# Two mixture-of-experts layers with shared path, token mixing and gated recurrent output

A Trainium2 kernel in Tile, and a series of changes to it. Each change is traced through the code, then its result is given.

The kernel splits fp32 matmul operands into a high and a low float32r part with `split`, and `mm3` sums three TensorE products of the parts in PSUM. In the routed stage `take` gathers 128 rows per block through `blk_t`, `turn_x` transposes and splits them, and `r_up`, `turn_h` and `r_down` run the expert chosen by `blk_e` and store to `o_d`. Blocks 0 to 63 always run in the main loop, while blocks 64 to 70 run in pairs, 70 alone, under `tc.If` in `maybe`, each body but the last also turning the rows of the next pair. Later stages run the remaining expert layers and a gated recurrence. Pools with a fixed number of slots per tag hold all tiles, and a slot passes on only when every access to its old tile is done.

## The inputs

The reference program's inputs, by name, type and shape:

~~~text
x: float32 [32, 128, 512]
cond_1024: float32 [32, 512]
itok_BxS_2_50255: int32 [32, 128]
L0_cond_router_w: float32 [8, 512]
L0_cond_router_t_w: float32 [8, 512]
L0_cond_router_bias: float32 [8]
L0_cond_sw1: float32 [1024, 512]
L0_cond_sw3: float32 [1024, 512]
L0_cond_sw2: float32 [512, 1024]
L0_cond_rw1: float32 [8, 256, 512]
L0_cond_rw2: float32 [8, 512, 256]
L0_ffn_Wp1: float32 [512, 128]
L0_ffn_bp1: float32 [128]
L0_ffn_Wp2: float32 [128, 8]
L0_ffn_bp2: float32 [8]
L0_ffn_W1: float32 [8, 512, 1024]
L0_ffn_b1: float32 [8, 1024]
L0_ffn_W2: float32 [8, 1024, 512]
L0_ffn_b2: float32 [8, 512]
L0_ffn_Wo: float32 [512, 512]
L0_ffn_bo: float32 [512]
L1_cond_time_maa_k: float32 [512]
L1_cond_time_maa_r: float32 [512]
L1_cond_w_recept: float32 [512, 512]
L1_cond_w_key: float32 [16, 512, 1024]
L1_cond_w_value: float32 [16, 1024, 512]
L1_ffn_wf: float32 [512, 512]
L1_ffn_uf: float32 [512, 512]
L1_ffn_bf: float32 [512]
L1_ffn_wi: float32 [512, 512]
L1_ffn_ui: float32 [512, 512]
L1_ffn_bi: float32 [512]
L1_ffn_wc: float32 [512, 512]
L1_ffn_uc: float32 [512, 512]
L1_ffn_bc: float32 [512]
L1_ffn_wo: float32 [512, 512]
L1_ffn_uo: float32 [512, 512]
L1_ffn_bo: float32 [512]
L1_ffn_in_c: float32 [512]
~~~

## The kernel

This version passes the check below. Parts that the changes do not touch are left out, as marked.

~~~python
from contextlib import ExitStack, contextmanager, nullcontext
import concourse.bass as bass
import concourse.tile as tile
from concourse import mybir
from concourse._compat import with_exitstack
from concourse.masks import make_identity, make_upper_triangular
F32 = mybir.dt.float32
I32 = mybir.dt.int32
U32 = mybir.dt.uint32
FR = mybir.dt.float32r
BF = mybir.dt.bfloat16
F16 = mybir.dt.float16
AF = mybir.ActivationFunctionType
ALU = mybir.AluOpType
AX = mybir.AxisListType
PSUM = bass.MemoryType.PSUM
DRAM = bass.MemoryType.DRAM
P = 128
D = 512
KD = D // P
NB = 32
N = NB * P
GB = 4
NG = NB // GB
GT = GB * P
E0 = 8
E1 = 16
CAP = N // E1
NSLOT = E1 * CAP
F1 = 1024
KF = F1 // P
HR = 256
WROW = KD * D + KD
RCOL = KD * HR
NBLK = (2 * N + E0 * (P - 1)) // P
NFULL = 2 * N // P
EPS = 1e-9
PARTS = (NB - 2 * GB, 2 * GB)
BIAS = {"W1a": 0, "W1b": 1, "W2a": 2}
SKIP = 1 << 16
LINE, SHIFT, RIGHT = 512 // 4, 64 // 4, 480 // 4
@with_exitstack
def tile_kernel(ctx: ExitStack, tc: tile.TileContext, a: dict, out: bass.AP):
    nc = tc.nc
    def mm(ps, lhsT, rhs, start, stop):
        nc.tensor.matmul(ps, lhsT=lhsT, rhs=rhs, start=start, stop=stop)
    def shifted(pool, n, by=SHIFT, **kw):
        return pool.tile([P, n + (LINE if by == SHIFT else by)], FR, **kw)[:, by : by + n]
    def split(hi, lo, src):
        first = nc.scalar.copy(hi, src).ins
        done = nc.vector.tensor_tensor(lo, src, hi.bitcast(F32), ALU.subtract).ins
        last_split[:] = first, done
        return done
    last_split = []
    @contextmanager
    def behind(both):
        with tc.issue_after(both[0]), tc.issue_after(both[1]):
            yield
    def mm3(ps, left, right, kd, start=True, stop=True):
        last = 3 * kd - 1
        for k in range(kd):
            for n, (hl, hr) in enumerate(((0, 0), (0, 1), (1, 0))):
                done = nc.tensor.matmul(
                    ps, lhsT=left(hl, k), rhs=right(hr, k),
                    start=start and k + n == 0, stop=stop and 3 * k + n == last,
                )
        return done.ins
    dram = ctx.enter_context(tc.tile_pool(name="dram", bufs=1, space=DRAM))
    hid_d = [dram.tile([n, P, KD * P], F32, tag=f"hid{i}", name=f"hid_d{i}") for i, n in enumerate(PARTS)]
    xh_d = [dram.tile([n, P, KD * P], F32, tag=f"xh{i}", name=f"xh_d{i}") for i, n in enumerate(PARTS)]
    x1_d = dram.tile([NB, P, KD, P], F32, tag="x1", name="x1_d")
    zo_d = [dram.tile([P, KD, GT], F32, tag=f"zo{g}", name=f"zo_d{g}") for g in range(NG)]
    bias_d = dram.tile([E0 * P, 3 * KD], F32, tag="bias", name="bias_d")
    v_d = dram.tile([N, D], F32, tag="v", name="v_d")
    sh_d = dram.tile([(NG // 2 + 1) * GT, D], F32, tag="sh", name="sh_d")
    o_d = dram.tile([NBLK * P, D], F32, tag="o", name="o_d")
    xk_d = dram.tile([N, D], F32, tag="xk", name="xk_d")
    res_d = dram.tile([NSLOT + P, D], F32, tag="res", name="res_d")
    const = ctx.enter_context(tc.tile_pool(name="const", bufs=1))
    ident = const.tile([P, P], F32, name="ident")
    make_identity(nc, ident)
    def load(name, shape, pool=const, eng=nc.gpsimd):
        t = pool.tile(shape, F32, name=name + "_sb", tag=name)
        eng.dma_start(out=t, in_=a[name])
        return t
    def load_row(name, n, pool=const):
        t = pool.tile([P, n], F32, name=name + "_bc", tag=name)
        nc.gpsimd.dma_start(out=t, in_=a[name].partition_broadcast(P))
        return t
# ... lines 90 to 94 left out
    slot_t = const.tile([P, NSLOT // P], U32, name="slot_t")
    gat_i = const.tile([P, NB], U32, name="gat_i")
    idxw = const.tile([P, NB], U32, name="idxw")
    seq_i = const.tile([P, NB], I32, name="seq_i")
    s0_i = const.tile([P, NB], U32, name="s0_i")
    s1_i = const.tile([P, NB], U32, name="s1_i")
    g0 = const.tile([P, NB], F32, name="g0")
    g1 = const.tile([P, NB], F32, name="g1")
    blk_t = const.tile([P, NBLK], U32, name="blk_t")
    blk_e = const.tile([P, NBLK], I32, name="blk_e")
    used_i = const.tile([P, 1], I32, name="used_i")
    hl = const.tile([P, KD, NB], F32, name="hl")
    bo3 = const.tile([P, KD], F32, name="bo3")
    nc.vector.tensor_scalar(bo3, bo0, 0.3, None, ALU.mult)
    nc.gpsimd.iota(seq_i, pattern=[[1, NB]], base=0, channel_multiplier=0)
    iota_b = const.tile([P, NB], F32, name="iota_b")
    nc.vector.tensor_copy(iota_b, seq_i)
    part_i = const.tile([P, 1], I32, name="part_i")
    nc.gpsimd.iota(part_i, pattern=[[0, 1]], base=0, channel_multiplier=1)
    part_f = const.tile([P, 1], F32, name="part_f")
    nc.vector.tensor_copy(part_f, part_i)
    pad = const.tile([P, 416 // 4], F32, name="pad")
    nc.gpsimd.memset(pad, 0.0)
    sw_ = ctx.enter_context(ExitStack())
    with ExitStack() as sa:
        kw = dict(reuse_waits="tile")
        raw_p = sa.enter_context(tc.tile_pool(name="raw_p", bufs=6, **kw))
        xh = sa.enter_context(tc.tile_pool(name="xh", bufs=KD, **kw))
        sxg = sa.enter_context(ExitStack())
        xgp = sxg.enter_context(tc.tile_pool(name="xgp", bufs=3, **kw))
        def fetch(src, name):
            t = raw_p.tile([P, D], F32, tag="raw", name=name)
            nc.sync.dma_start(out=t, in_=src)
            return t
        NSW = KF * NG
        KEPT = KF * (NG // 2)
# ... lines 131 to 133 left out
        def fetch_sw(n, which=range(3)):
            if n < KEPT + KF:
                sw_raw.setdefault(n, {}).update(
                    {i: fetch(a["sw"][n % KF, i], f"swr_{n}_{i}") for i in which}
                )
        def split_sw(n, which=range(3)):
            if n >= KEPT:
                c = n % KF
                if n < KEPT + KF:
                    if c % 2 == 0:
                        kept_u[c // 2] = wh.tile([P, 2, 2, 2, KD, P], FR, tag="w", name=f"kept_u{c}")
                    if c % 4 == 0:
                        kept_d[c // 4] = dn_p.tile([P, 4, 2, D], FR, tag="d", name=f"kept_d{c}")
                sw_hl[n] = kept_u[c // 2][:, c % 2], kept_d[c // 4][:, c % 4]
            if n < KEPT + KF:
                if n not in sw_hl:
                    up = swu.tile([P, 2, 2, KD, P], FR, tag="u", name=f"swu_{n}")
                    sw_hl[n] = up, swd.tile([P, 2, D], FR, tag="d", name=f"swd_{n}")
# ... lines 152 to 158 left out
        def fetch_x(g):
            if g < NG:
                x_raw[g] = [fetch(a["x"][g][:, k, :], f"xraw_{g}_{k}") for k in range(KD)]
        def split_x(g):
            if g < NG:
                xhl[g] = []
                for k, raw in enumerate(x_raw.pop(g)):
                    t = xh.tile([P, 2, GT], FR, tag="x", name=f"xhl_{g}_{k}")
                    split(t[:, 0], t[:, 1], raw)
                    xhl[g].append(t)
        def shared(groups, pools, hook, done, mid=None, before_last=None, more=False):
            tp, ps_acc, ps_mm = pools
            acts, accs = {}, {}
            def up(n):
# ... lines 173 to 175 left out
                for w in range(2):
                    ps.append(ps_mm.tile([P, GT], F32, tag="mm", name=f"p{w}_{n}"))
# ... lines 178 to 180 left out
                sg = tp.tile([P, GT], F32, tag="sg", bufs=1, name=f"sg_{n}")
# ... lines 182 to 184 left out
                act = tp.tile([P, 2, GT], FR, tag="act", bufs=2, name=f"as_{n}")
# ... lines 186 to 188 left out
            def down(n):
                g, c = divmod(n, KF)
                if c == 0:
                    accs[g] = [ps_acc.tile([P, D], F32, tag="acc", name=f"acc_{g}_{j}") for j in range(GB)]
# ... lines 193 to 201 left out
            for n in range(first, last + 1):
# ... lines 203 to 213 left out
                if c == (KF - 2 if n < KEPT + KF else 3) and (g < groups[-1] or more):
                    fetch_x(g + 1)
            if before_last is not None:
                before_last()
            down(last)
        srw = sa.enter_context(ExitStack())
        with ExitStack() as s0:
            def take(i):
                if i < NBLK:
                    pool, tag = (xgp, "xg") if i < NFULL else (bx, "xgm")
                    xg[i] = pool.tile([P, D], F32, tag=tag, name=f"xg_{i}")
                    nc.gpsimd.indirect_dma_start(
                        out=xg[i], out_offset=None, in_=a["x_rows"],
                        in_offset=bass.IndirectOffsetOnAxis(ap=blk_t[:, i : i + 1], axis=0),
                    )
            def turn_x(i, pool, tag, bufs=2):
                if i < NBLK:
                    x = xg.pop(i)
                    pt = ps_x.tile([P, KD, P], F32, tag="t", name=f"ptx_{i}")
                    for k in range(KD):
                        nc.tensor.transpose(pt[:, k, :], x[:, bass.ts(k, P)], ident)
                    if tag != "xb":
                        xb[i] = pool.tile([P, 2, KD, P], FR, tag=tag, bufs=bufs, name=f"xb_{i}")
                    else:
                        x2 = shifted(pool, 2 * KD * P, tag=tag, bufs=bufs, name=f"xb_{i}")
                        xb[i] = x2.rearrange("p (h k q) -> p h k q", h=2, k=KD)
                    split(xb[i][:, 0], xb[i][:, 1], pt)
            xg, xb = {}, {}
            s1, ps_x, ps_u = ExitStack(), None, None
            swu = s0.enter_context(tc.tile_pool(name="swu", bufs=2, **kw))
            swd = s0.enter_context(tc.tile_pool(name="swd", bufs=2, **kw))
            srt = s0.enter_context(ExitStack())
            rt = srt.enter_context(tc.tile_pool(name="rt", bufs=1, side="right", **kw))
            tp = s0.enter_context(tc.tile_pool(name="tp0", bufs=1, **kw))
# ... lines 248 to 251 left out
            ps_acc = s0.enter_context(tc.tile_pool(name="ps_acc0", bufs=4, space=PSUM, **kw))
            s_mm = s0.enter_context(ExitStack())
            ps_mm = s_mm.enter_context(tc.tile_pool(name="ps_mm0", bufs=3, space=PSUM, side="right", **kw))
            ps_r = s_mm.enter_context(tc.tile_pool(name="ps_r0", bufs=1, space=PSUM, side="right", **kw))
            pools = (tp, ps_acc, ps_mm)
            def rtile(shape, name, dt=F32, tag=None):
                return rt.tile(shape, dt, name=name, tag=tag or name)
# ... lines 259 to 298 left out
            def seq_bias():
                ps = ps_r.tile([P, NB, E0], F32, tag="r", name="ps_tb")
# ... lines 301 to 311 left out
            def fetch_r(i):
                g, k = divmod(i, KD)
                if 0 < g < NG:
                    xrs[i] = fetch(a["x"][g][:, k, :], f"xr_{g}_{k}")
            def router(i):
# ... lines 317 to 319 left out
                else:
                    xk = rt.tile([P, 2, GT], FR, tag="xr", bufs=2, name=f"xrhl_{g}_{k}")
                    split(xk[:, 0], xk[:, 1], xrs.pop(i))
                if k == 0:
                    rps[g] = ps_r.tile([2 * E0, GT], F32, tag="r", name=f"rt_{g}")
# ... lines 325 to 328 left out
            def scores():
                ps = ps_r.tile([P, NB, 2 * E0], F32, tag="r", name="ps_z")
                for b in range(NB):
                    g, j = divmod(b, GB)
                    nc.tensor.transpose(ps[:, b, :], zt[:, g, bass.ts(j, P)], ident[: 2 * E0, : 2 * E0])
                nc.vector.tensor_tensor(z, ps[:, :, :E0], tbias, ALU.add)
                nc.vector.tensor_tensor(z, z, ps[:, :, E0:], ALU.add)
            def places(flags, n, pre):
                ps = ps_r.tile([P, NB, n], F32, tag="r", name=f"{pre}_all")
# ... lines 338 to 350 left out
                ps = ps_r.tile([P, NB, n], F32, tag="r", name=f"{pre}_in")
# ... lines 352 to 366 left out
            def invert(out, his, los, nblk, pre):
                yield
                ps = ps_r.tile([P, nblk], F32, tag="r", name=f"{pre}_inv")
                pairs = [(hi[:, b : b + 1], lo[:, b : b + 1], b) for hi, lo in zip(his, los) for b in range(NB)]
                for m, (hi, lo, b) in enumerate(pairs):
                    oq = rt.tile([P, P], F16, tag="oq", bufs=8, name=f"{pre}_oq_{m}")
                    nc.vector.tensor_scalar(oq, iota_h, lo, None, ALU.is_equal)
                    oi = rt.tile([P, nblk], F16, tag=f"{pre}_oi", bufs=8, name=f"{pre}_oi_{m}")
# ... lines 375 to 381 left out
            def choose():
# ... lines 383 to 415 left out
                nc.vector.tensor_reduce(first, before, AX.X, ALU.add)
                end = rtile([P, E0], "end")
                nc.vector.tensor_tensor(end, first, nblk, ALU.add)
                nc.vector.tensor_copy(used_i, end[:, E0 - 1 :])
                base = rtile([P, E0], "base")
# ... lines 421 to 494 left out
            def store(g, accs):
                for j in range(GB):
                    ends = g == NG // 2 - 1
                    pool, tag, bufs = (raw_p, "raw", 6) if ends else (tp, "sh", 2)
                    sh = pool.tile([P, D], F32, tag=tag, bufs=bufs, name=f"sh_{g}_{j}")
                    nc.scalar.copy(sh, accs[j])
                    b = g * GB + j
                    (nc.sync if ends else nc.scalar).dma_start(out=sh_d[b * P : (b + 1) * P, :], in_=sh)
            steps = []
            NR = NG * KD
            def cut(m):
                return min(NR, KD + (NR - KD) * (m - 1) // 15) if m > 0 else 0
            def mid0(n, w):
                if n < KF:
                    m = 2 * n + w
                    for i in range(cut(m), cut(m + 1)):
                        router(i)
                    for i in range(cut(m + 1), cut(m + 2)):
                        fetch_r(i)
                    if n + w == 1:
                        seq_bias()
            r12 = []
            def hook2(g, c):
# ... lines 518 to 520 left out
                if g == 1 or (g == 2 and c < 5):
# ... lines 522 to 524 left out
                    if g == 2 and c == 4:
# ... lines 526 to 529 left out
                        rw_p = srw.enter_context(tc.tile_pool(name="rw_p", bufs=1, side="right", **kw))
                        r12[:] = [rw_p.tile([P, 2, E0 * RCOL], FR, name=n) for n in ("r2", "r1")][::-1]
# ... lines 532 to 546 left out
            def first_turns():
                nonlocal ps_x, ps_u
                s_mm.close()
                R = dict(space=PSUM, side="right", **kw)
                ps_x = s1.enter_context(tc.tile_pool(name="ps_x", bufs=2, **R))
                ps_u = s1.enter_context(tc.tile_pool(name="ps_u", bufs=2, **R))
                turn_x(0, tp, "act")
            shared(range(NG // 2), pools, hook2, store, mid0, first_turns)
            r1, r2 = r12
        with s1:
            bx = s1.enter_context(tc.tile_pool(name="bx", bufs=2, **kw))
            ps_o = s1.enter_context(tc.tile_pool(name="ps_o", bufs=2, space=PSUM, **kw))
            ps_h = s1.enter_context(tc.tile_pool(name="ps_h", bufs=2, space=PSUM, **kw))
            us, hb = {}, {}
            last_up = []
            def first_col(i):
                return nc.tensor.value_load(blk_e[0:1, i : i + 1], min_val=0, max_val=(E0 - 1) * RCOL)
            def r_up(i, e=None):
                if e is None:
                    with tc.issue_after(last_up[0]) if last_up else nullcontext():
                        e = first_col(i)
                x = xb.pop(i)
                pu = ps_u.tile([P, HR], F32, tag="u", name=f"pur_{i}")
                last_up[:] = [
                    mm3(pu, lambda h, k: x[:, h, k, :], lambda h, k: r1[:, h, bass.ds(e + k * HR, HR)], KD)
                ]
                u = bx.tile([P, HR], F32, tag="ge", name=f"ge_{i}")
                nc.scalar.activation(u, pu, AF.Gelu)
                us[i] = (u, e)
            def turn_h(i):
                u, e = us.pop(i)
                pt = ps_h.tile([P, HR // P, P], F32, tag="t", name=f"pth_{i}")
                for k in range(HR // P):
                    nc.tensor.transpose(pt[:, k, :], u[:, bass.ts(k, P)], ident)
                h = bx.tile([P, 2, HR // P, P], FR, tag="hb" if i < NFULL else "hbm", name=f"hbr_{i}")
                split(h[:, 0], h[:, 1], pt)
                hb[i] = (h, e)
            def r_down(i):
                h, e = hb.pop(i)
                po = ps_o.tile([P, D], F32, tag="o", name=f"por_{i}")
                mm3(po, lambda q, k: h[:, q, k, :], lambda q, k: r2[:, q, bass.ds(e + k * D, D)], HR // P)
                ob = bx.tile([P, D], F32, tag="ob", name=f"obr_{i}")
                nc.vector.tensor_copy(ob, po)
                return nc.sync.dma_start(out=o_d[i * P : (i + 1) * P, :], in_=ob).ins
            pairs = [range(i, min(i + 2, NBLK)) for i in range(NFULL, NBLK, 2)] + [range(0)]
            FIRST, STEP = 16, 6
            def maybe(n):
                es = [first_col(i) for i in pairs[n]]
                with tc.If(used > pairs[n][0]):
                    for i, e in zip(pairs[n], es):
                        r_up(i, e)
                    for m in range(2):
                        for i in pairs[n][m : m + 1]:
                            turn_h(i)
                        for i in pairs[n + 1][m : m + 1]:
                            turn_x(i, xh, "x", KD)
                    for i in pairs[n]:
                        r_down(i)
                last_up.clear()
            for i in range(NFULL + 1):
                if i < NFULL:
                    r_up(i)
                    if i + 1 < NFULL:
                        turn_x(i + 1, bx, "xb")
                    if i + 3 < NFULL:
                        take(i + 3)
                if i > 0:
                    stored = r_down(i - 1)
                if i < NFULL:
                    turn_h(i)
                n, step = divmod(i - FIRST, STEP)
                if i == FIRST - 4:
                    engines = (nc.tensor, nc.scalar, nc.vector, nc.sync)
                    used = nc.values_load(
                        used_i[0:1, 0:1], engines=[x.engine for x in engines], min_val=NFULL, max_val=NBLK
                    )
                if FIRST - 6 <= i < FIRST - 4:
                    turn_x(pairs[0][i - FIRST + 6], xh, "x", KD)
                m, ahead = divmod(i - FIRST + STEP + 4, STEP)
                if ahead == 0 and 0 <= m < len(pairs):
                    for q in pairs[m]:
                        take(q)
                        nc.sync.dma_start(out=o_d[q * P : (q + 1) * P, :], in_=xg[q])
                if step == 0 and 0 <= n < len(pairs) - 1:
                    maybe(n)
                if i == NFULL - 16:
                    with tc.issue_after(stored):
                        fetch_x(NG // 2)
                if i == NFULL - 10:
# ... lines 636 to 640 left out
        wh = sw_.enter_context(tc.tile_pool(name="wh", bufs=4, side="right", **kw))
        wg = sw_.enter_context(tc.tile_pool(name="wg", bufs=3, side="right", **kw))
        wbc = sw_.enter_context(tc.tile_pool(name="wbc", bufs=4, side="right", **kw))
        po_p = sw_.enter_context(tc.tile_pool(name="po_p", bufs=1, side="right", **kw))
        condS = po_p.tile([P, KD, NB], F32, name="condS")
        idxb = po_p.tile([P, NB], U32, name="idxb")
        new_i = po_p.tile([P, NB], I32, name="new_i")
        ones = po_p.tile([P, P], F32, name="ones2")
# ... lines 649 to 656 left out
        def get_o(b, cp, bufs):
            o = []
            for n, idx in enumerate((s0_i, s1_i)):
                o.append(cp.tile([P, D], F32, tag=f"o{n}", bufs=bufs, name=f"o{n}_{b}"))
# ... lines 661 to 664 left out
            if b < NG // 2 * GB or b >= NB - GB:
                r = b if b < NG // 2 * GB else b - NB + GB + NG // 2 * GB
                shs[b] = cp.tile([P, D], F32, tag="sh", bufs=2 * bufs if bufs > 1 else 1, name=f"shc_{b}")
                nc.sync.dma_start(out=shs[b], in_=sh_d[r * P : (r + 1) * P, :])
            o.append(cp.tile([P, KD, P], F32, tag="xc", bufs=bufs, name=f"xc_{b}"))
# ... lines 670 to 672 left out
        def combine(b, ps_t):
# ... lines 674 to 676 left out
            pt = ps_t.tile([P, KD, P], F32, tag="t", name=f"pth_{b}")
# ... lines 678 to 689 left out
        def where(b):
            return divmod(b, PARTS[0])
        def policy(b0, b1, sm, ps_t, room=None):
            nb = b1 - b0
            three = [P, nb, E0]
            def stile(shape, name):
                return sm.tile(shape, F32, bufs=1, tag=f"pol_{name}", name=f"{name}_{b0}")
            pp = ps_t.tile([P, nb], F32, tag="t", name=f"pol_{b0}")
# ... lines 698 to 705 left out
            pl = ps_t.tile(three, F32, tag="t", name=f"pl_{b0}")
# ... lines 707 to 744 left out
            def by_place(out, v):
                nc.vector.tensor_tensor(tmp, sel, v.unsqueeze(1).to_broadcast(all2), ALU.mult)
                nc.vector.tensor_reduce(out, tmp, AX.X, ALU.add)
# ... lines 748 to 769 left out
        AHEAD = 3
        def fetch_w(i):
            if i < len(todo):
                kind, b = order[todo[i]]
                raws[i] = wg.tile([P, WROW], F32, tag="raw", name=f"rawB_{i}")
# ... lines 775 to 779 left out
                if kind == "W1a":
                    bcol[b] = wbc.tile([P, 3 * KD], F32, tag="b", name=f"b_{b}")
# ... lines 782 to 785 left out
        def bias_of(kind, b, o, n=1):
            return bcol[b][:, BIAS[kind] * KD + o : BIAS[kind] * KD + o + n]
        def split_w(i):
            if i < len(todo):
                raw = raws.pop(i)
                kind, b = order[todo[i]]
                if b == 0:
                    ws[kind] = wh.tile([P, 2, KD, D], FR, tag="w", name=f"wB_{kind}")
# ... lines 794 to 804 left out
        with ExitStack() as s2:
            dn_p = s2.enter_context(tc.tile_pool(name="dn_p", bufs=2, side="right", **kw))
            split_sw(KEPT)
            pad2 = dn_p.tile([P, 320 // 4], F32, bufs=1, name="pad2")
            nc.gpsimd.memset(pad2, 0.0)
            tp = s2.enter_context(tc.tile_pool(name="tp2", bufs=2, **kw))
            cp = s2.enter_context(tc.tile_pool(name="cp", bufs=2, **kw))
            sm = s2.enter_context(tc.tile_pool(name="sm", bufs=1, **kw))
            ps_acc = s2.enter_context(tc.tile_pool(name="ps_acc2", bufs=4, space=PSUM, **kw))
            ps_mm = s2.enter_context(tc.tile_pool(name="ps_mm2", bufs=3, space=PSUM, **kw))
            ps_t = s2.enter_context(tc.tile_pool(name="ps_t2", bufs=1, space=PSUM, **kw))
# ... lines 816 to 828 left out
            def sums(g, c):
                if when.get((g, c)):
                    b = when[g, c].pop(0)
                    combine(b, ps_t)
                    n = flat.index(b) + 2
                    if n < len(flat):
                        get_o(flat[n], cp, 3)
            def between(n, w):
                if w == 0:
                    sums(*divmod(n - 1, KF))
# ... lines 839 to 848 left out
            def keep(g, accs):
                for j in range(GB):
                    b = g * GB + j
                    shs[b] = cp.tile([P, D], F32, tag="sh", bufs=6, name=f"shc_{b}")
                    nc.scalar.copy(shs[b], accs[j])
                    if g == last:
                        i = h * GB + j
                        nc.scalar.dma_start(out=sh_d[i * P : (i + 1) * P, :], in_=shs[b])
# ... lines 857 to 859 left out
    with ExitStack() as sb:
        kw = dict(reuse_waits="tile")
        lp = sb.enter_context(tc.tile_pool(name="lp", bufs=2, **kw))
        bp = sb.enter_context(tc.tile_pool(name="bp", bufs=1, **kw))
        rp = sb.enter_context(tc.tile_pool(name="rp", bufs=2, **kw))
        wb = sb.enter_context(tc.tile_pool(name="wb", bufs=1, **kw))
        x1p = sb.enter_context(tc.tile_pool(name="x1p", bufs=1, **kw))
        rTp = sb.enter_context(tc.tile_pool(name="rTp", bufs=1, **kw))
        sc = sb.enter_context(ExitStack())
        cb = sc.enter_context(tc.tile_pool(name="cb", bufs=1, **kw))
        ps_u = sb.enter_context(tc.tile_pool(name="ps_uB", bufs=2, space=PSUM, **kw))
        ps_o = sb.enter_context(tc.tile_pool(name="ps_oB", bufs=1, space=PSUM, **kw))
        ps_t = sb.enter_context(tc.tile_pool(name="ps_tB", bufs=2, space=PSUM, **kw))
        ps_b = sb.enter_context(tc.tile_pool(name="ps_bB", bufs=3, space=PSUM, **kw))
        PB = 2
        HF = F1 // 2
        raw_b = {}
        def fetch_b(name):
            given = a[name].rearrange("p k n -> p (k n)")
            raw_b[name] = []
            for q, tag in enumerate(("dx", "xk")):
                raw = bp.tile([P, KD * D // 2], F32, tag=tag, name=f"raw_{name}{q}")
                nc.sync.dma_start(out=raw, in_=given[:, bass.ts(q, KD * D // 2)])
                raw_b[name].append(raw)
        def weight_b(name):
            pair = wb.tile([P, 2, KD, D], FR, tag=name, name=f"{name}_hl")
            flat = pair.rearrange("p h k n -> p h (k n)")
            for q, raw in enumerate(raw_b.pop(name)):
                s = bass.ts(q, KD * D // 2)
                split(flat[:, 0, s], flat[:, 1, s], raw)
            return pair
        seqs, end_p = {}, None
        def seq(p, queue=nc.sync):
            if (p, queue) not in seqs:
                seqs[p, queue] = queue.value_load(
                    seq_i[0:1, p : p + 1], min_val=0, max_val=PARTS[where(p)[0]] - 1
                )
            return seqs[p, queue]
        def rows_of(t, p, queue=nc.sync):
            return t[bass.ds((seq(p, queue) + where(p)[0] * PARTS[0]) * P, P), :]
        xs = {}
        hid_raw, hid_hl, ues, hbs, pos, pss = {}, {}, {}, {}, {}, {}
        rTs, xks, xrs = {}, {}, {}
        def fetch_hid(b):
            if b < NB:
                hid_raw[b] = lp.tile([P, KD, P], F32, tag="hid", name=f"hidB_{b}")
                nc.sync.dma_start(out=hid_raw[b].rearrange("p k q -> p (k q)"), in_=by_seq(hid_d, b))
        def by_seq(t, p):
            return t[where(p)[0]][bass.ds(seq(p), 1)].rearrange("o p q -> (o p) q")
        def fetch_xh(c):
            if c < NB // PB:
                xs[c] = lp.tile([P, PB, KD, P], F32, tag="x", bufs=1, name=f"xB_{c}")
                for j in range(PB):
                    nc.sync.dma_start(
                        out=xs[c][:, j].rearrange("p k q -> p (k q)"), in_=by_seq(xh_d, c * PB + j)
                    )
        def split_hid(b):
            if b < NB:
                raw = hid_raw.pop(b)
                hid_hl[b] = lp.tile([P, 2, KD, P], FR, tag="hidhl", name=f"hidhl_{b}")
                split(hid_hl[b][:, 0], hid_hl[b][:, 1], raw)
        def up(b, half):
            w = ws["W1" + half]
            pu = ps_u.tile([P, HF], F32, tag="u", name=f"pu_{b}{half}")
            mm3(pu, lambda h, k: hid_hl[b][:, h, k, :], lambda h, k: w[:, h, k, :], KD)
            ues[b, half] = rp.tile([P, HF], F32, tag="ue", name=f"ue_{b}{half}")
            nc.scalar.copy(ues[b, half], pu)
        def bend(b, half):
            ue = ues.pop((b, half))
            pt = ps_t.tile([P, KD, P], F32, tag="t", name=f"pt_{b}{half}")
            for f in range(KD):
                nc.tensor.transpose(pt[:, f, :], ue[:, bass.ts(f, P)], ident)
            hf = rp.tile([P, KD, P], F32, tag="hf", name=f"hf_{b}{half}")
            for f in range(KD):
                nc.scalar.activation(hf[:, f, :], pt[:, f, :], AF.Gelu, bias=bias_of("W1" + half, b, f))
            hbs[b, half] = rp.tile([P, 2, KD, P], FR, tag="hb", bufs=3, name=f"hb_{b}{half}")
            split(hbs[b, half][:, 0], hbs[b, half][:, 1], hf)
        def down(b, half):
            w, hb = ws["W2" + half], hbs.pop((b, half))
            if half == "a":
                pos[b] = ps_o.tile([P, D], F32, tag="o", name=f"po_{b}")
            mm3(
                pos[b], lambda h, k: hb[:, h, k, :], lambda h, k: w[:, h, k, :], KD,
                half == "a", half == "b",
            )
            if half == "b":
                pss[b] = rp.tile([P, D], F32, tag="ps", bufs=1, name=f"ps_{b}")
                nc.scalar.copy(pss[b], pos.pop(b))
        def turn_r(b):
            c, j = divmod(b, PB)
            ps = pss.pop(b)
            pt = ps_t.tile([P, KD, P], F32, tag="t", name=f"pr_{b}")
            for o in range(KD):
                nc.tensor.transpose(pt[:, o, :], ps[:, bass.ts(o, P)], ident)
            if j == 0:
                rTs[c] = rTp.tile([P, 2, KD, PB * P], FR, tag="rT", name=f"rT_{c}")
# ... lines 956 to 961 left out
        def close(c, last=False):
            xh, rT = xs.pop(c), rTs.pop(c)
            n1 = KD * PB * (P + 1)
            x1 = x1p.tile([P, n1 - n1 % LINE + SHIFT], F32, tag="x1", name=f"x1_{c}")
            x1 = x1[:, :n1].rearrange("p (k b q) -> p k b q", k=KD, b=PB)
            nc.gpsimd.tensor_copy(x1[:, :, :, 0], condS[:, :, bass.ts(c, PB)])
            dx = bp.tile([P, KD, PB, P], F32, tag="dx", name=f"dx_{c}")
            xk = bp.tile([P, KD, PB, P], F32, tag="xk", name=f"xk_{c}")
            def mix_k(k0, k1):
                s = slice(k0, k1)
                nc.vector.tensor_tensor(dx[:, s], x1[:, s, :, :P], x1[:, s, :, 1:], ALU.subtract)
                for k in range(k0, k1):
                    done = nc.vector.scalar_tensor_tensor(
                        xk[:, k], dx[:, k], maa_k[:, k : k + 1], x1[:, k, :, 1:], ALU.mult, ALU.add
                    )
                return done.ins
            for o2 in range(KD // 2):
                pb = ps_b.tile([P, 2, PB * P], F32, tag="b", name=f"pb_{c}_{o2}")
# ... lines 980 to 1003 left out
        def mix_r(c, pool, tag):
# ... lines 1005 to 1009 left out
            if pool is not end_p:
                xrs[c] = pool.tile([P, 2, KD, PB, P], FR, tag=tag, name=f"xr_{c}")
# ... lines 1012 to 1015 left out
        def send_k(b, queue=nc.sync):
            c, j = divmod(b, PB)
            pt = ps_t.tile([P, KD, P], F32, tag="t", name=f"ptB_{b}")
            for k in range(KD):
                nc.tensor.transpose(pt[:, k, :], xks[c][0][:, k, j, :], ident)
            rows = rp.tile([P, D], F32, tag="rows", bufs=2, name=f"rows_{b}")
            nc.scalar.copy(rows, pt.rearrange("p k q -> p (k q)"))
            return queue.dma_start(out=rows_of(xk_d, b, queue), in_=rows).ins
        def send_v(b):
            c, j = divmod(b, PB)
            pv = ps_b.tile([P, D], F32, tag="b", name=f"pv_{b}")
            mm3(pv, lambda h, k: xrs[c][:, h, k, j, :], lambda h, k: wrec[:, h, k, :], KD)
            tag = "rows" if b < NB - 6 else ("ue", "hf")[b % 2]
            r = rp.tile([P, D], F32, tag=tag, bufs=2, name=f"r_{b}")
            nc.scalar.copy(r, pv)
            nc.sync.dma_start(out=rows_of(v_d, b), in_=r)
# ... lines 1032 to 1034 left out
        at = 0
        def used():
            nonlocal at
            split_w(at + AHEAD)
            at += 1
        for b in range(-1, NB + 1):
# ... lines 1041 to 1082 left out
            if late == GB and step == 2:
                sc.close()
                end_p = sb.enter_context(tc.tile_pool(name="end_p", bufs=1, **kw))
# ... lines 1086 to 1109 left out
    with ExitStack() as sd:
        kw = dict(reuse_waits="tile")
        R = dict(side="right", **kw)
        first_p = sf.enter_context(tc.tile_pool(name="first_p", bufs=1, **kw))
        swb = sd.enter_context(ExitStack())
        ewb = swb.enter_context(tc.tile_pool(name="ewb", bufs=4, **kw))
        er = sd.enter_context(tc.tile_pool(name="er", bufs=6, **R))
        ex = sd.enter_context(tc.tile_pool(name="ex", bufs=2, **R))
        ewa = sd.enter_context(tc.tile_pool(name="ewa", bufs=8, **R))
        ep = sd.enter_context(tc.tile_pool(name="ep", bufs=2, **R))
        tq = sd.enter_context(tc.tile_pool(name="tq", bufs=3, **R))
        ps_h = sd.enter_context(tc.tile_pool(name="ps_hD", bufs=3, space=PSUM, **kw))
        ps_t = sd.enter_context(tc.tile_pool(name="ps_tD", bufs=2, space=PSUM, **kw))
        ps_o = sd.enter_context(tc.tile_pool(name="ps_oD", bufs=3, space=PSUM, **kw))
        NS = CAP // P
        NPC = 8 * E1
        raws, pieces, rows_, xes, hs, pos = {}, {}, {}, {}, {}, {}
        def fetch_piece(p):
            if p < NPC:
                e, i = divmod(p, 8)
                raws[p] = er.tile([P, 1024], F32, tag="raw", name=f"rawD_{p}")
                nc.sync.dma_start(out=raws[p], in_=a["w_key"][e, i] if i < 4 else a["w_value"][e, i - 4])
        def split_piece(p):
            if p < NPC:
                raw = raws.pop(p)
                ew = ewb if p % 12 >= 8 and p < NPC - 8 else ewa
                pieces[p] = ew.tile([P, 2, 1024], FR, tag="w", name=f"wD_{p}")
                split(pieces[p][:, 0], pieces[p][:, 1], raw)
        def fetch_rows(e):
            if e < E1:
                rows_[e] = ex.tile([P, NS, D], F32, tag="rows", name=f"rowsD_{e}")
                for s in range(NS):
                    i = e * NS + s
                    nc.gpsimd.indirect_dma_start(
                        out=rows_[e][:, s, :], out_offset=None, in_=xk_d,
                        in_offset=bass.IndirectOffsetOnAxis(ap=slot_t[:, i : i + 1], axis=0),
                    )
        def turn_rows(e):
            if e < E1:
                xe = rows_.pop(e)
                xe2 = shifted(ex, 2 * KD * CAP, tag="xe", name=f"xe_{e}")
                xes[e] = xe2.rearrange("p (h k q) -> p h k q", h=2, k=KD)
                for s in range(NS):
                    pt = ps_t.tile([P, KD, P], F32, tag="t", name=f"ptD_{e}_{s}")
                    for k in range(KD):
                        nc.tensor.transpose(pt[:, k, :], xe[:, s, bass.ts(k, P)], ident)
                    split(xes[e][:, 0, :, bass.ts(s, P)], xes[e][:, 1, :, bass.ts(s, P)], pt)
        def use_piece(p):
            e, i = divmod(p, 8)
            w = pieces.pop(p)
            if i == 0:
                hs[e] = ep.tile([P, 2, KF, CAP], FR, tag="h", name=f"hD_{e}")
            if i < 4:
                wk = w.rearrange("p h (k f) -> p h k f", k=KD)
                ph = ps_h.tile([P, 2, CAP], F32, tag="h", name=f"phD_{p}")
# ... lines 1165 to 1169 left out
                rl = tq.tile([P, 2, CAP], F32, tag="rl", name=f"rl_{p}")
                nc.scalar.activation(rl, ph, AF.Relu)
                h = tq.tile([P, 2, CAP], F32, tag="hf", name=f"hf_{p}")
# ... lines 1173 to 1175 left out
            else:
                wv = w.rearrange("p h (f d) -> p h f d", f=2)
                for s in range(NS):
                    if i == 4:
                        pos[s] = ps_o.tile([P, D], F32, tag="o", name=f"poD_{e}_{s}")
# ... lines 1181 to 1184 left out
                if i == 7:
                    for s in range(NS):
                        ob = tq.tile([P, D], F32, tag="ob", name=f"ob_{e}_{s}")
# ... lines 1188 to 1190 left out
        AHEAD, RAW = 8, 6
# ... lines 1192 to 1201 left out
        for p in range(NPC):
# ... lines 1203 to 1208 left out
            if p == NPC - 12:
                c = first_p.tile([P, D], F32, tag="c0", name="c_0")
                nc.sync.dma_start(out=c, in_=a["in_c"].partition_broadcast(P))
                cT = first_p.tile([P, 2, KD, P], FR, tag="cT0", name="cT_0")
                pt = ps_t.tile([P, KD, P], F32, tag="t", name="ptC_0")
# ... lines 1214 to 1216 left out
            if p == NPC - 9:
                swb.close()
                uci = sf.enter_context(tc.tile_pool(name="uci", bufs=1, **kw))
                uc, first_part = {}, {}
                def weight(name, pool, stage, bufs, tag="raw", parts=2, queue=nc.sync, pair=None):
                    if pair is None:
                        pair = pool.tile([P, 2, KD * D], FR, tag=name, name=f"{name}_hl")
                    flat = a[name].rearrange("p k n -> p (k n)")
                    w = KD * D // parts
                    for h in range(parts):
                        raw = stage.tile([P, w], F32, tag=tag, bufs=bufs, name=f"raw_{name}{h}")
# ... lines 1228 to 1234 left out
    with sf:
        kw = dict(reuse_waits="tile")
        ZS = 2
        zop = sf.enter_context(tc.tile_pool(name="zop", bufs=4, side="right", **kw))
        uf_p = sf.enter_context(tc.tile_pool(name="uf_p", bufs=1, side="right", **kw))
        sx = sf.enter_context(ExitStack())
        wx_p = sx.enter_context(tc.tile_pool(name="wx_p", bufs=1, side="right", **kw))
        keep_p = sf.enter_context(tc.tile_pool(name="keep_p", bufs=1, **kw))
        yp = sf.enter_context(tc.tile_pool(name="yp", bufs=2, **kw))
        gp = sf.enter_context(tc.tile_pool(name="gp", bufs=1, **kw))
        ps_g = sf.enter_context(tc.tile_pool(name="ps_g", bufs=4, space=PSUM, **kw))
        ps_c = sf.enter_context(tc.tile_pool(name="ps_cF", bufs=1, space=PSUM, **kw))
        ps_y = sf.enter_context(tc.tile_pool(name="ps_yF", bufs=1, space=PSUM, **kw))
        ps_z = sf.enter_context(tc.tile_pool(name="ps_zF", bufs=2, space=PSUM, **kw))
        ys = {}
        def get_y(b):
            y = yp.tile([P, D], F32, tag="y", name=f"y_{b}")
# ... lines 1252 to 1255 left out
            r = yp.tile([P, D], F32, tag="r", name=f"r_{b}")
# ... lines 1257 to 1259 left out
        LEAD = 2
        for b in range(LEAD):
            first_got = get_y(b)
        zp = sf.enter_context(tc.tile_pool(name="zp", bufs=2, **kw))
        zs = {}
        def gate_y(b):
# ... lines 1266 to 1270 left out
            if j == 0:
                zs[g] = zp.tile([P, 2, KD, GT], FR, tag="z", name=f"z_{g}")
            pt = ps_y.tile([P, KD, P], F32, tag="t", name=f"ptF_{b}")
# ... lines 1274 to 1277 left out
        def turn(c, t):
            pt = ps_c.tile([P, KD, P], F32, tag="t", name=f"ptC_{t}")
            for k in range(KD):
                nc.tensor.transpose(pt[:, k, :], c[:, bass.ts(k, P)], ident)
            cT = gp.tile([P, 2, KD, P], FR, tag="cT", name=f"cT_{t}")
            split(cT[:, 0], cT[:, 1], pt)
            return cT
        def from_x(t, ps, which, start, stop):
            g, j = divmod(t, GB)
            for n in which:
                if start:
                    ps[n] = ps_g.tile([P, D], F32, tag="g", name=f"ps_{n}_{t}")
                done = mm3(ps[n], lambda h, k: zs[g][:, h, k, bass.ts(j, P)], lambda h, k: wx[n][:, h, k, :], KD, start, stop)
            return done
        def from_c(t, n, ps, cT, start, stop):
            if start:
                ps[n] = ps_g.tile([P, D], F32, tag="g", name=f"ps_{n}_{t}")
            return mm3(ps[n], lambda h, k: cT[:, h, k, :], lambda h, k: uc[n][:, h, k, :], KD, start, stop)
        def gate(t, n, ps, v, bias):
            v[n] = gp.tile([P, D], F32, tag="v" + n, name=f"v_{n}_{t}")
            nc.vector.tensor_tensor(v[n], ps[n], bias[n], ALU.add)
            nc.scalar.activation(v[n], v[n], AF.Tanh if n == "c" else AF.Sigmoid)
            if n == "i":
                nc.vector.tensor_tensor(v["i"], v["i"], v["c"], ALU.mult)
        def new_c(t, v, c):
            nc.vector.tensor_tensor(v["f"], v["f"], c, ALU.mult)
            new = gp.tile([P, D], F32, tag="c", bufs=2, name=f"c_{t + 1}")
            nc.vector.tensor_tensor(new, v["f"], v["i"], ALU.add)
            return new
        pos, zos, x1s = {}, {}, {}
        def unit(n, k0=0, k1=KD):
# ... lines 1309 to 1312 left out
            if k0 == 0:
                pool, tag = ((ps_z, "z"), (ps_z, "z"), (ps_y, "t"), (ps_g, "g"))[o if last else 0]
                pos[o] = pool.tile([P, GT], F32, tag=tag, name=f"poF_{g}_{o}")
# ... lines 1316 to 1322 left out
            elif g >= NG - 1 - ZS:
                if o % 2 == 0:
                    zok = zop.tile([P, 2, GT], F32, tag="raw", name=f"zok_{g}_{o}")
                    zos[g, o], zos[g, o + 1] = zok[:, 0, :], zok[:, 1, :]
                nc.scalar.copy(zos[g, o], po)
            else:
                zo = yp.tile([P, GT], F32, tag="zo", name=f"zo_{g}_{o}")
                nc.scalar.copy(zo, po)
                nc.scalar.dma_start(out=zo_d[g][:, o, :], in_=zo)
        def load_groups(pool, tag, todo):
            t = pool.tile([P, len(todo), KD, GT], F32, tag=tag, name="in_" + "_".join(f"{d}{g}" for d, g in todo))
# ... lines 1334 to 1346 left out
        def load_part(pool, tag, d, g, o, parts=1):
            t = pool.tile([P, parts, GT], F32, tag=tag, name=f"in_{d}{g}_{o}")
# ... lines 1349 to 1359 left out
        wx_hl = {n: wx_p.tile([P, 2, KD * D], FR, tag="w" + n, name=f"w{n}_hl") for n in "ifc"}
# ... lines 1361 to 1375 left out
        for t in range(NB):
# ... lines 1377 to 1396 left out
            if t == NB - 3:
                stash = {}
                for n in "cif":
                    from_x(NB - 1, ps, n, True, True)
                    stash[n] = gp.tile([P, D], F32, tag="s" + n, name=f"stash_{n}")
# ... lines 1402 to 1413 left out
            if t == NB - 3:
                sx.close()
                op = sf.enter_context(tc.tile_pool(name="op", bufs=1, side="right", **kw))
# ... lines 1417 to 1419 left out
                uo1 = op.tile([P, 2, KD, D], FR, tag="uo", name="uo_hl")
                for k in range(KD):
                    raw = yp.tile([P, D], F32, tag="yr"[k % 2], name=f"raw_uo{k}")
# ... lines 1423 to 1438 left out
        for o in range(KD):
            pool, tag = (ps_c, "t") if o == 0 else (ps_g, "g")
            cu.append(pool.tile([P, P], F32, tag=tag, name=f"cu_{o}"))
            mm3(cu[o], lambda h, k: uo1[:, h, k, bass.ts(o, P)], lambda h, k: cT[:, h, k, :], KD)
        def to_z(o):
            mm3(
                pos[o], lambda h, k: uo1[:, h, k, bass.ts(o, P)],
                lambda h, k: cT[:, h, k, :].unsqueeze(1).to_broadcast([P, GB, P]), KD, False, True,
            )
# ... lines 1448 to 1451 left out
        for n, (g, o) in enumerate(units):
            if g == NG - 1:
                to_z(o)
                src = pos.pop(o)
                h = yp.tile([P, GT], F32, tag="y", name=f"hF_{g}_{o}")
# ... lines 1457 to 1469 left out
def kernel(**inputs):
# ... lines 1471 to 1474 left out
    def rows(m):
        k, n = m.shape[-2:]
        return m.reshape(*m.shape[:-2], k // P, P, n).swapaxes(-3, -2)
    def col(v):
        return v.reshape(*v.shape[:-1], -1, P).swapaxes(-1, -2)
    l0c, l0f, l1c, l1f = "L0_cond_", "L0_ffn_", "L1_cond_", "L1_ffn_"
    def halves(w, bias):
        return [
            np.concatenate([w[n].reshape(E0, P, KD * D), col(bias[n])], axis=2).reshape(E0 * P, WROW)
            for n in range(2)
        ]
# ... lines 1486 to 1533 left out
    for name, v in given.items():
        v = np.ascontiguousarray(v)
        arrays[f"in_{name}_dram"] = v
        args[name] = nc.dram_tensor(
            f"in_{name}_dram", v.shape, mybir.dt.from_np(v.dtype), kind="ExternalInput"
        ).ap()
    out = nc.dram_tensor("out_dram", (NG, P, KD, GT), F32, kind="ExternalOutput").ap()
# ... lines 1541 to 1545 left out
~~~

## The check

Each version is built for the chip and then run in the instruction-level simulator with its race detector on. The run must end, and the outputs must be finite and agree with the reference within bounds. A version can fail by a data race (a PSUM bank conflict among them), a semaphore race, a deadlock, NaN or inf, wrong values, a read of memory that it has not written, or a refusal by the build. The simulator fills memory that was never written with NaN and refuses most reads of bytes that still belong to an earlier tile. Tile gives a tile its slot at its first write; tiles of one tag take their slots in the order in which the code first writes them, while other ready work may be reordered; a deadlock over slots is found when the kernel is built.

## Change 1, to the kernel above

This one passes the check and is taken as given; a later change starts from it.

~~~diff
--- before.py
+++ after.py
@@ -220,8 +220,8 @@
         with ExitStack() as s0:
             def take(i):
                 if i < NBLK:
-                    pool, tag = (xgp, "xg") if i < NFULL else (bx, "xgm")
-                    xg[i] = pool.tile([P, D], F32, tag=tag, name=f"xg_{i}")
+                    tag, bufs = ("xg", 3) if i < NFULL else ("xgm", 2)
+                    xg[i] = xgp.tile([P, D], F32, tag=tag, bufs=bufs, name=f"xg_{i}")
                     nc.gpsimd.indirect_dma_start(
                         out=xg[i], out_offset=None, in_=a["x_rows"],
                         in_offset=bass.IndirectOffsetOnAxis(ap=blk_t[:, i : i + 1], axis=0),
~~~

## Change 2, on top of change 1

~~~diff
--- before.py
+++ after.py
@@ -232,7 +232,7 @@
                     pt = ps_x.tile([P, KD, P], F32, tag="t", name=f"ptx_{i}")
                     for k in range(KD):
                         nc.tensor.transpose(pt[:, k, :], x[:, bass.ts(k, P)], ident)
-                    if tag != "xb":
+                    if tag == "act":
                         xb[i] = pool.tile([P, 2, KD, P], FR, tag=tag, bufs=bufs, name=f"xb_{i}")
                     else:
                         x2 = shifted(pool, 2 * KD * P, tag=tag, bufs=bufs, name=f"xb_{i}")
@@ -599,7 +599,7 @@
                         for i in pairs[n][m : m + 1]:
                             turn_h(i)
                         for i in pairs[n + 1][m : m + 1]:
-                            turn_x(i, xh, "x", KD)
+                            turn_x(i, bx, "xbm")
                     for i in pairs[n]:
                         r_down(i)
                 last_up.clear()
@@ -621,7 +621,7 @@
                         used_i[0:1, 0:1], engines=[x.engine for x in engines], min_val=NFULL, max_val=NBLK
                     )
                 if FIRST - 6 <= i < FIRST - 4:
-                    turn_x(pairs[0][i - FIRST + 6], xh, "x", KD)
+                    turn_x(pairs[0][i - FIRST + 6], bx, "xbm")
                 m, ahead = divmod(i - FIRST + STEP + 4, STEP)
                 if ahead == 0 and 0 <= m < len(pairs):
                     for q in pairs[m]:
~~~

The change moves the transposed, split tail blocks from `xh` tag "x" to shifted tiles in `bx` under tag "xbm" with two buffers. Two things are to be checked: whether both `r_up` calls in `maybe` finish reading the "xbm" slots before `turn_x` rewrites them for `pairs[n + 1]`, and whether `bx` with two more 2 * KD * P + LINE slots fits in SBUF.

`turn_x` passes its default `bufs=2`, so "xbm" gets two slots. At i = 10 and 11 `turn_x(pairs[0][i - FIRST + 6], bx, "xbm")` fills both, with blocks 64 and 65. Their readers are the `mm3` calls of `r_up` inside `with tc.If(used > pairs[n][0])`, reached at i = 16 with n = 0. The same body then runs `turn_x(i, bx, "xbm")` for blocks 66 and 67, whose `split` must write fresh "xbm" tiles with no slot free.

In code order both `r_up` calls come first. But the block is scheduled as one unit, and nothing outside it interleaves with it. `xb[64]` and `xb[65]` were written before it and the branch may not be taken, so their releases stand after it. The body waits for a slot, the slot for the release, and the release for the end of the body.

Space does not decide. Two slots of 1152 * 4 = 4608 bytes add 9 KiB; in the loop `raw_p` 12, `xh` 16, `xgp` 10, `rw_p` 128 and `bx` 32 make 198 KiB beside `const`. The scheduler has no order to emit.

Verdict: it deadlocks.

Result: the version deadlocked.

~~~text
DeadlockException: Deadlock detected!
Tile xb_66_4333 (needed by I-4334, InstTensorCopy from kernel.py::50) is waiting for a slot of tag 'xbm' of pool 'bx' (bufs=2); all of that tag's slots are held by xb_64_3927, xb_65_3987.
If the tiles on a line above must be live at the same time, raise bufs= for their tag or give some of them another tag.
  line 1541, in kernel: with tile.TileContext(nc) as tc:
~~~

## Change 3, to the kernel above

~~~diff
--- before.py
+++ after.py
@@ -232,7 +232,7 @@
                     pt = ps_x.tile([P, KD, P], F32, tag="t", name=f"ptx_{i}")
                     for k in range(KD):
                         nc.tensor.transpose(pt[:, k, :], x[:, bass.ts(k, P)], ident)
-                    if tag != "xb":
+                    if tag == "act":
                         xb[i] = pool.tile([P, 2, KD, P], FR, tag=tag, bufs=bufs, name=f"xb_{i}")
                     else:
                         x2 = shifted(pool, 2 * KD * P, tag=tag, bufs=bufs, name=f"xb_{i}")
@@ -599,7 +599,7 @@
                         for i in pairs[n][m : m + 1]:
                             turn_h(i)
                         for i in pairs[n + 1][m : m + 1]:
-                            turn_x(i, xh, "x", KD)
+                            turn_x(i, bx, "xbm")
                     for i in pairs[n]:
                         r_down(i)
                 last_up.clear()
~~~

The change puts the tail blocks turned inside `maybe` in `bx` under "xbm", and uses the shifted layout for every tag except "act". Two things are to be checked: whether the first pair's `xh` "x" tiles, now 2 * KD * P + LINE elements wide, fit along with that pool's other tiles, and whether two "xbm" slots in `bx` fit and serve successive pairs across the `tc.If` blocks.

A slot is as large as the largest tile of its tag. `shifted` asks for 2 * KD * P + LINE = 1152 elements, 4608 bytes, and the [P, 2, GT] tiles of `split_x` need 4096. Four "x" slots of 4608 bytes hold either kind, and the first pair takes two of them at i = 10 and 11. That place is sound.

"xbm" has two slots in `bx`, 9 KiB. At i = 16 `maybe(0)` reads blocks 64 and 65 from `xh` and writes 66 and 67 into the two empty "xbm" slots. At i = 22 `maybe(1)` reads 66 and 67 in `r_up` and then calls `turn_x(i, bx, "xbm")` for block 68, with 0 slots free.

`xb[66]` and `xb[67]` were written in an earlier block, and their last readers are in this body. The body is scheduled as one unit and may be skipped, so the releases of tiles that come into it from outside stand after it. The write of `xb[68]` waits for a release that waits for the block's end, and the block cannot end without that write.

Verdict: it deadlocks.

Result: the version deadlocked.

~~~text
DeadlockException: Deadlock detected!
Tile xb_68_4752 (needed by I-4753, InstTensorCopy from kernel.py::50) is waiting for a slot of tag 'xbm' of pool 'bx' (bufs=2); all of that tag's slots are held by xb_66_4333, xb_67_4347.
If the tiles on a line above must be live at the same time, raise bufs= for their tag or give some of them another tag.
  line 1541, in kernel: with tile.TileContext(nc) as tc:
~~~

## Change 4, to the kernel above

This one passes the check and is taken as given; a later change starts from it.

~~~diff
--- before.py
+++ after.py
@@ -232,7 +232,7 @@
                     pt = ps_x.tile([P, KD, P], F32, tag="t", name=f"ptx_{i}")
                     for k in range(KD):
                         nc.tensor.transpose(pt[:, k, :], x[:, bass.ts(k, P)], ident)
-                    if tag != "xb":
+                    if tag == "act":
                         xb[i] = pool.tile([P, 2, KD, P], FR, tag=tag, bufs=bufs, name=f"xb_{i}")
                     else:
                         x2 = shifted(pool, 2 * KD * P, tag=tag, bufs=bufs, name=f"xb_{i}")
@@ -621,7 +621,7 @@
                         used_i[0:1, 0:1], engines=[x.engine for x in engines], min_val=NFULL, max_val=NBLK
                     )
                 if FIRST - 6 <= i < FIRST - 4:
-                    turn_x(pairs[0][i - FIRST + 6], xh, "x", KD)
+                    turn_x(pairs[0][i - FIRST + 6], bx, "xbm")
                 m, ahead = divmod(i - FIRST + STEP + 4, STEP)
                 if ahead == 0 and 0 <= m < len(pairs):
                     for q in pairs[m]:
~~~

## Change 5, on top of change 4

~~~diff
--- before.py
+++ after.py
@@ -621,7 +621,7 @@
                         used_i[0:1, 0:1], engines=[x.engine for x in engines], min_val=NFULL, max_val=NBLK
                     )
                 if FIRST - 6 <= i < FIRST - 4:
-                    turn_x(pairs[0][i - FIRST + 6], bx, "xbm")
+                    turn_x(pairs[0][i - FIRST + 6], xh, "x", KD)
                 m, ahead = divmod(i - FIRST + STEP + 4, STEP)
                 if ahead == 0 and 0 <= m < len(pairs):
                     for q in pairs[m]:
~~~

The change returns the first tail pair from `bx` "xbm" to `xh` "x", so every tail block now takes a shifted tile there. Two things are to be checked: whether every "x" slot is large enough for both the 2 * KD * P + LINE tile and the [P, 2, GT] tiles of `split_x`, and whether the KD slots are released in time for each pair and for `split_x(NG // 2)`.

`shifted` asks for 1024 + 128 = 1152 elements, 4608 bytes, and its slice ends at element 1040. A `split_x` tile has 1024 elements, 4096 bytes. Slots of one tag take the larger size, so each "x" slot is 4608 bytes. In the version it starts from, blocks 66 and up already use shifted "x" tiles, so `xh` stays at 4 * 4608 bytes = 18 KiB, and `bx` gives up the 9 KiB of "xbm". Both tiles fit and no pool needs more room.

The tiles for `shared(range(NG // 2), ...)` come before the loop in code order. Blocks 64 and 65 take two slots at i = 10 and 11. `maybe(0)` at i = 16 reads them and writes 66 and 67 into the other two, so its body needs no slot that it holds itself. `maybe(1)` at 22 puts 68 and 69 where 64 and 65 were, and `maybe(2)` at 28 puts 70 into a slot freed after `maybe(1)`. `maybe(3)` at 34 turns nothing, since `pairs[4]` is `range(0)`. `split_x(NG // 2)` follows the `fetch_x` at i = 48, when all four slots' readers lie behind it.

Verdict: it passes the check.

Result: the version passed the check.

## Change 6, to the kernel above

~~~diff
--- before.py
+++ after.py
@@ -578,7 +578,7 @@
                 pt = ps_h.tile([P, HR // P, P], F32, tag="t", name=f"pth_{i}")
                 for k in range(HR // P):
                     nc.tensor.transpose(pt[:, k, :], u[:, bass.ts(k, P)], ident)
-                h = bx.tile([P, 2, HR // P, P], FR, tag="hb" if i < NFULL else "hbm", name=f"hbr_{i}")
+                h = bx.tile([P, 2, HR // P, P], FR, tag="hb", name=f"hbr_{i}")
                 split(h[:, 0], h[:, 1], pt)
                 hb[i] = (h, e)
             def r_down(i):
~~~

The change gives the tail blocks' split `h` tiles the tag "hb", which the main blocks use, in place of their own tag "hbm". Two things are to be checked: whether the two "hb" slots of `bx` cover `hb[i]` from the round around `maybe` plus the tiles `turn_h` writes inside `tc.If`, and whether each `r_down` reads its tile before that slot is rewritten.

`bx` has `bufs=2`, so "hb" has two slots. Iteration 16 runs `r_up(16)`, then `stored = r_down(i - 1)` for block 15, then `turn_h(16)`, which writes `hb[16]`. `divmod(i - FIRST, STEP)` is then (0, 0), so `maybe(0)` follows with `hb[16]` still unread; its reader, `r_down(16)`, stands in iteration 17. The body of `tc.If` calls `turn_h(64)` and `turn_h(65)`, which write two "hb" tiles, and the block needs two "hb" slots for them. One of two is free.

A slot is not rewritten while its tile has a pending reader, so nothing is overwritten early; the block has to wait for `r_down(16)`. That call writes a `po` tile of tag "o" in `ps_o`. Tiles of one tag are first written in code order, and the `po` tiles of blocks 64 and 65, written inside the block, come first. The block is also one unit, so `r_down(16)` cannot slip into it.

The circle is closed: the block waits for the slot of `hb[16]`, that slot waits for `r_down(16)`, and `r_down(16)` waits for the block.

Verdict: it deadlocks.

Result: the version deadlocked.

~~~text
DeadlockException: Deadlock detected!
Tile xg_68_4474 (needed by I-4477, InstDMACopy from kernel.py::225) is waiting for a slot of tag 'xgm' of pool 'bx' (bufs=2); all of that tag's slots are held by xg_66_4055, xg_67_4060.
Tile xg_21_4454 (needed by I-4457, InstDMACopy from kernel.py::225) is waiting for a slot of tag 'xg' of pool 'xgp' (bufs=3); all of that tag's slots are held by xg_18_4201, xg_19_4253, xg_20_4402.
Tile hbr_64_4325 (needed by I-4291, BassTileConditionalBlock from kernel.py::595) is waiting for a slot of tag 'hb' of pool 'bx' (bufs=2); only 1 of that tag's slots is held (by hbr_16_4270), but this control-flow block can't start until as many are free as its body uses.
If the tiles on a line above must be live at the same time, raise bufs= for their tag or give some of them another tag.
[cut]
~~~
